# A change to a kernel

A Trainium2 kernel in Tile for eight cores. Each change is traced through the code before it is run; then its result is given, and at the end why.

## The inputs

From the reference program:

~~~python
kernel_name = 'mk_seq_preln_d1_jaxref_r8_8ba3ef'
~~~

The reference program's inputs, by name, type and shape, before any split over the cores:

~~~text
L0_attn_x: bfloat16 [4, 1024, 128]
L0_attn_Wq: bfloat16 [128, 128]
L0_attn_bq: bfloat16 [128]
L0_attn_Wk: bfloat16 [128, 128]
L0_attn_bk: bfloat16 [128]
L0_attn_Wv: bfloat16 [128, 128]
L0_attn_bv: bfloat16 [128]
L0_attn_Wo: bfloat16 [128, 128]
L0_attn_bo: bfloat16 [128]
L0_ffn_Wg: bfloat16 [128, 8]
L0_ffn_Ws1: bfloat16 [128, 256]
L0_ffn_Ws3: bfloat16 [128, 256]
L0_ffn_Ws2: bfloat16 [256, 128]
L0_ffn_We1: bfloat16 [8, 128, 256]
L0_ffn_We3: bfloat16 [8, 128, 256]
L0_ffn_We2: bfloat16 [8, 256, 128]
~~~

## The kernel

This version passes the check below.

~~~python
from contextlib import ExitStack
import ml_dtypes
import numpy as np
from concourse import bass, mybir
BF = mybir.dt.bfloat16
FH = mybir.dt.float16
F32 = mybir.dt.float32
ACT = mybir.ActivationFunctionType
ALU = mybir.AluOpType
ENG = mybir.EngineType
EPS = 1e-5
H, NS = 16, 4
MASKED = -60000.0
SCALE = 1.0 / float(np.sqrt(8.0))
def input_shard_spec():
    return {"L0_attn_x": (("core_a", "core_b"), None, None)}
def kernel(tc, ins, outs):
    nc = tc.nc
    out = outs[0]
    x = ins["L0_attn_x"]
    pid = nc.partition_id()
    par = nc.snap(pid & 1)
    k = np.arange(128)[:, None]
    i = np.arange(64)[None, :]
    masks = np.stack([np.where(k <= 2 * i + p, 0.0, MASKED) for p in range(2)], 0).astype(np.float16)
    mask_d = nc.inline_tensor(masks, name="causal_masks")
    hm = np.zeros((128, H, 128), np.float16)
    for h in range(H):
        hm[8 * h : 8 * h + 8, h, :] = 1.0
    hm_d = nc.inline_tensor(hm, name="head_masks")
    id_d = nc.inline_tensor(np.eye(128, dtype=ml_dtypes.bfloat16), name="ident")
    idh_d = nc.inline_tensor(np.eye(128, dtype=np.float16), name="ident_h")
    sel = np.zeros((8, 8, 128), np.float16)
    for e in range(8):
        sel[e, e, :] = 1.0
    sel_d = nc.inline_tensor(sel, name="expert_sel")
    with ExitStack() as st:
        cp = st.enter_context(tc.sbuf_pool(name="const", bufs=1))
        wk = st.enter_context(tc.sbuf_pool(name="work", bufs=2))
        pp = st.enter_context(tc.sbuf_pool(name="probs", bufs=8))
        sm = st.enter_context(tc.sbuf_pool(name="small", bufs=4))
        ff = st.enter_context(tc.sbuf_pool(name="ffn", bufs=4))
        psS = st.enter_context(tc.psum_pool(name="psS", bufs=2))
        psA = st.enter_context(tc.psum_pool(name="psA", bufs=1))
        psH = st.enter_context(tc.psum_pool(name="psH", bufs=2))
        x_sb = cp.tile([128, 8, 128], BF, name="x_sb")
        xv = x[0].rearrange("(s p) d -> p s d", p=128)
        ident = cp.tile([128, 128], BF, name="ident_sb")
        wraw = cp.tile([128, 4, 128], BF, name="wraw")
        bqk = cp.tile([128, 2], BF, name="bqk")
        hmask = cp.tile([128, H, 128], FH, name="hmask")
        bvo = cp.tile([128, 2, 128], BF, name="bvo")
        cmask = cp.tile([128, 64], FH, name="cmask")
        idh = cp.tile([128, 128], FH, name="idh")
        xq = cp.tile([128, NS, 128], BF, name="xq")
        wg = cp.tile([128, 8], BF, name="wg")
        esel = cp.tile([8, 8, 128], FH, name="esel")
        w1 = cp.tile([128, 9, 256], BF, name="w1")
        w3 = cp.tile([128, 9, 256], BF, name="w3")
        w2 = cp.tile([128, 9, 2, 128], BF, name="w2")
        def attn_in(nm):
            return ins["L0_attn_" + nm]
        def ffn_in(nm):
            return ins["L0_ffn_" + nm]
        nc.sync.dma_start(out=x_sb[:, 0:2, :], in_=xv[:, 0:2, :])
        nc.scalar.dma_start(out=ident[:], in_=id_d[:, :])
        nc.sync.dma_start(out=wraw[:, 0, :], in_=attn_in("Wq")[:, :])
        nc.scalar.dma_start(out=wraw[:, 1, :], in_=attn_in("Wk")[:, :])
        nc.sync.dma_start(out=idh[:], in_=idh_d[:, :])
        nc.sync.dma_start(out=bqk[:, 0:1], in_=attn_in("bq")[:, None])
        nc.sync.dma_start(out=bqk[:, 1:2], in_=attn_in("bk")[:, None])
        nc.sync.dma_start(out=hmask[:, 0:8, :], in_=hm_d[:, 0:8, :])
        nc.sync.dma_start(out=wraw[:, 2, :], in_=attn_in("Wv")[:, :])
        nc.sync.dma_start(out=bvo[:, 0, :], in_=attn_in("bv")[None, :].to_broadcast([128, 128]))
        nc.sync.dma_start(out=hmask[:, 8:16, :], in_=hm_d[:, 8:16, :])
        nc.sync.dma_start(out=x_sb[:, 2:8, :], in_=xv[:, 2:8, :])
        nc.sync.dma_start(out=wraw[:, 3, :], in_=attn_in("Wo")[:, :])
        nc.sync.dma_start(out=bvo[:, 1, :], in_=attn_in("bo")[None, :].to_broadcast([128, 128]))
        nc.gpsimd.dma_start(out=cmask[:], in_=mask_d[bass.ds(par, 1), :, :].rearrange("o k i -> (o k) i"))
        nc.gpsimd.dma_start(
            out=xq[:], in_=x[0].rearrange("(j p t) d -> p j t d", p=128, t=2)[:, :, bass.ds(par, 1), :].rearrange("p j t d -> p j (t d)")
        )
        nc.sync.dma_start(out=wg[:], in_=ffn_in("Wg")[:, :])
        nc.sync.dma_start(out=esel[:], in_=sel_d[:, :, :])
        nc.sync.dma_start(out=w1[:, 8, :], in_=ffn_in("Ws1")[:, :])
        nc.sync.dma_start(out=w3[:, 8, :], in_=ffn_in("Ws3")[:, :])
        nc.sync.dma_start(out=w2[:, 8], in_=ffn_in("Ws2").rearrange("(c f) d -> f c d", f=128))
        nc.sync.dma_start(out=w1[:, 0:8, :], in_=ffn_in("We1").rearrange("e d f -> d e f"))
        nc.sync.dma_start(out=w3[:, 0:8, :], in_=ffn_in("We3").rearrange("e d f -> d e f"))
        for c in range(2):
            nc.sync.dma_start(out=w2[:, 0:8, c, :], in_=ffn_in("We2").rearrange("e (c f) d -> c f e d", f=128)[c])
        nhalf = cp.tile([128, 8], F32, name="nhalf")
        vaug = cp.tile([128, 8, H, 9], BF, name="vaug")
        bqkf = cp.tile([128, 2], F32, name="bqkf")
        idf = cp.tile([128, 128], F32, name="idf")
        wT = cp.tile([128, 3, 128], BF, name="wT")
        woT = cp.tile([128, 128], F32, name="woT")
        epst = cp.tile([128, 1], F32, name="epst")
        xn = cp.tile([128, 8, 128], FH, name="xn")
        xT = cp.tile([128, 8, 128], FH, name="xT")
        kT = cp.tile([128, 8, 128], FH, name="kT")
        qm = [cp.tile([128, H, 128], FH, name=f"qm{j}") for j in range(NS)]
        mv = cp.tile([128, 8, 2], F32, name="mv")
        rstd = cp.tile([128, 8], F32, name="rstd")
        xb = cp.tile([128, NS, 128], F32, name="xb")
        osb = [cp.tile([128, 128], BF, name=f"osb{j}") for j in range(NS)]
        every = [cp.tile([128, 8, 128], BF, name=f"every{j}") for j in range(NS)]
        xTq = xT[:].rearrange("p s t -> p (s t)").rearrange("p (j i t) -> p j i t", j=NS, t=2)
        sched = tc.manual_schedule(engines={ENG.PE, ENG.Activation, ENG.DVE, ENG.Pool})
        st.enter_context(sched)
        def bn(src, mvt):
            stt = sm.tile([128, 6], F32, name="bnst")
            nc.vector.bn_stats(stt[:], src)
            nc.vector.bn_aggr(mvt, stt[:])
        def p_stats(j):
            for s in (2 * j, 2 * j + 1):
                bn(x_sb[:, s, :], mv[:, s, :])
        def p_rstd_pool(j):
            sl = slice(2 * j, 2 * j + 2)
            ve = sm.tile([128, 2], F32, name="ve")
            nc.vector.tensor_scalar_add(ve[:], mv[:, sl, 1], EPS)
            nc.gpsimd.tensor_tensor(rstd[:, sl], ve[:], nhalf[:, 0:2], ALU.pow)
        def p_xn(j, eng):
            for s in (2 * j, 2 * j + 1):
                eng.tensor_scalar(xn[:, s, :], x_sb[:, s, :], mv[:, s, 0:1], rstd[:, s : s + 1], ALU.subtract, ALU.mult)
        def p_xT(j):
            sl = slice(2 * j, 2 * j + 2)
            pt = psH.tile([128, 2, 128], FH, tag="hg", name="pt")
            for s in (2 * j, 2 * j + 1):
                nc.tensor.transpose(pt[:, s - 2 * j, :], xn[:, s, :], idh[:])
            nc.vector.tensor_copy(xT[:, sl, :], pt[:])
        def p_qk(j):
            sl = slice(2 * j, 2 * j + 2)
            pk = psH.tile([128, 512], F32, tag="hg", name="pk")
            nc.tensor.matmul(pk[:, 0:128], wT[:, 0, :], xTq[:, j, :, bass.ds(par, 1)], start=True, stop=True)
            nc.tensor.matmul(pk[:, 256:512], wT[:, 1, :], xT[:, sl, :], start=True, stop=True)
            q = wk.tile([128, 128], FH, name="q")
            nc.vector.tensor_scalar_add(q[:], pk[:, 0:128], bqkf[:, 0:1])
            kp = pk[:, 256:512].rearrange("p (s t) -> p s t", s=2)
            if j == 0:
                nc.scalar.activation(kT[:, sl, :], kp, ACT.Identity, bias=bqkf[:, 1:2])
            else:
                nc.vector.tensor_scalar_add(kT[:, sl, :], kp, bqkf[:, 1:2])
            n = 8 if j < 2 else 4
            eng = nc.vector if j < 2 else nc.gpsimd
            for g in range(0, H, n):
                eng.tensor_tensor(qm[j][:, g : g + n, :], q[:].unsqueeze(1).to_broadcast([128, n, 128]), hmask[:, g : g + n, :], ALU.mult)
        def p_v(j):
            pv_ = psH.tile([128, 2, 128], F32, tag="hg", name="pvp")
            for s in (2 * j, 2 * j + 1):
                nc.tensor.matmul(pv_[:, s - 2 * j, :], xT[:, s, :], wT[:, 2, :], start=True, stop=True)
            for s in (2 * j, 2 * j + 1):
                nc.vector.tensor_tensor(
                    vaug[:, s, :, 0:8],
                    pv_[:, s - 2 * j, :].rearrange("p (h d) -> p h d", h=H),
                    bvo[:, 0, :].rearrange("p (h d) -> p h d", h=H),
                    ALU.add,
                )
        units = []
        for j in range(NS):
            order = [2 * j, 2 * j + 1] + list(range(2 * j))
            for kb in order:
                if kb == 2 * j + 1:
                    units.append((j, kb, list(range(16)), 64))
                else:
                    units.append((j, kb, list(range(8)), 0))
                    units.append((j, kb, list(range(8, 16)), 0))
        n_u = len(units)
        s_tiles, p_tiles, pv_t = {}, {}, {}
        last_of = {j: max(u for u in range(n_u) if units[u][0] == j) for j in range(NS)}
        pv_left = {j: sum(len(un[2]) for un in units if un[0] == j) for j in range(NS)}
        pv_first = {j: True for j in range(NS)}
        def e_qk(u):
            j, kb, heads, c0 = units[u]
            n = len(heads)
            s = psS.tile([128, 1024], F32, tag="S", name="S")
            s_tiles[u] = s
            for g in range(2):
                hs = heads[g * n // 2 : (g + 1) * n // 2]
                m = kb >= 2 * j
                nc.tensor.matmul(
                    s[:, 512 * g : 512 * (g + 1)], kT[:, kb, :], qm[j][:, hs[0] : hs[-1] + 1, c0:128], start=True, stop=not m
                )
                if m:
                    sv = s[:, 512 * g : 512 * (g + 1)].rearrange("p (h q) -> p h q", h=n // 2)[:, :, 0:64]
                    nc.tensor.matmul(sv, idh[:], cmask[:].unsqueeze(1).to_broadcast([128, n // 2, 64]), start=False, stop=True)
        def e_exp(u):
            j, kb, heads, c0 = units[u]
            n, w = len(heads), 128 - c0
            p = pp.tile([128, n, w], BF, tag="P", name="P")
            p_tiles[u] = p
            nc.scalar.activation(p[:], s_tiles.pop(u)[:].rearrange("p (h q) -> p h q", h=n), ACT.Exp, scale=SCALE)
        def e_pv(u):
            j, kb, heads, c0 = units[u]
            if j not in pv_t:
                pv_t[j] = psA.tile([128, H, 9], F32, tag="pv", name="pv")
            p = p_tiles.pop(u)
            for a, h in enumerate(heads):
                pv_left[j] -= 1
                nc.tensor.matmul(
                    pv_t[j][c0:128, h, :], p[:, a, :], vaug[:, kb, h, :], start=pv_first[j], stop=pv_left[j] == 0, skip_group_check=True
                )
                pv_first[j] = False
        x1s, x2Ts, ys = {}, {}, {}
        def g_post(j, tail):
            pv = pv_t[j]
            rl = sm.tile([128, H], F32, name="rl")
            nc.vector.reciprocal(rl[:], pv[:, :, 8])
            a = wk.tile([128, H, 8], F32, name="a")
            nc.vector.tensor_tensor(a[:], pv[:, :, 0:8], rl[:].unsqueeze(2).to_broadcast([128, H, 8]), ALU.mult)
            yield
            pt = psH.tile([128, 128], F32, tag="hg", name="pat")
            nc.tensor.transpose(pt[:], a[:].rearrange("p h d -> p (h d)"), idf[:])
            aT = wk.tile([128, 128], F32, name="aT")
            nc.vector.tensor_copy(aT[:], pt[:])
            yield
            po = psH.tile([128, 128], F32, tag="hg", name="po")
            nc.tensor.matmul(po[:], aT[:], woT[:], start=True, stop=True)
            x1 = wk.tile([128, 128], F32, name="x1")
            x1s[j] = x1
            nc.vector.tensor_tensor(x1[:], po[:], xb[:, j, :], ALU.add)
            mv2 = sm.tile([128, 2], F32, name="mv2")
            bn(x1[:], mv2[:])
            ve = sm.tile([128, 1], F32, name="ve2")
            nc.vector.tensor_scalar_add(ve[:], mv2[:, 1:2], EPS)
            r2 = sm.tile([128, 1], F32, name="r2")
            nc.gpsimd.tensor_tensor(r2[:], ve[:], nhalf[:, 0:1], ALU.pow)
            yield
            xn2 = wk.tile([128, 128], FH, name="xn2")
            nc.vector.tensor_scalar(xn2[:], x1[:], mv2[:, 0:1], r2[:], ALU.subtract, ALU.mult)
            pt2 = psH.tile([128, 128], FH, tag="hg", name="pt2")
            nc.tensor.transpose(pt2[:], xn2[:], idh[:])
            x2T = wk.tile([128, 9, 128], FH, name="x2T")
            x2Ts[j] = x2T
            nc.vector.tensor_copy(x2T[:, 8, :], pt2[:])
            yield
            pg = psH.tile([128, 8], F32, tag="hg", name="pg")
            nc.tensor.matmul(pg[:], x2T[:, 8, :], wg[:], start=True, stop=True)
            th = sm.tile([128, 8], F32, name="th")
            nc.scalar.activation(th[:], pg[:], ACT.Tanh, scale=0.5)
            g = sm.tile([128, 8], F32, name="g")
            nc.vector.tensor_scalar(g[:], th[:], 0.5, 0.5, ALU.mult, ALU.add)
            m8 = sm.tile([128, 8], F32, name="m8")
            nc.vector.max(m8[:], g[:])
            den = sm.tile([128, 1], F32, name="den")
            nc.vector.tensor_tensor(den[:], m8[:, 0:1], m8[:, 1:2], ALU.add)
            nc.vector.memset(m8[:, 2:8], -1.0)
            rest = sm.tile([128, 8], F32, name="rest")
            nc.vector.match_replace(rest[:], m8[:], g[:], 0.0)
            rden = sm.tile([128, 1], F32, name="rden")
            nc.vector.reciprocal(rden[:], den[:])
            seln = sm.tile([128, 8], F32, name="seln")
            nc.vector.tensor_tensor(seln[:], g[:], rest[:], ALU.subtract)
            wgt = sm.tile([128, 8], FH, name="wgt")
            nc.vector.tensor_scalar(wgt[:], seln[:], rden[:], None, ALU.mult)
            yield
            if tail:
                yield from g_ffn_unit(j, 8, tail)
            pwt = psH.tile([8, 128], FH, tag="hg", name="pwt")
            nc.tensor.transpose(pwt[:], wgt[:], idh[:])
            wgT = sm.tile([8, 128], FH, name="wgT")
            nc.vector.tensor_copy(wgT[:], pwt[:])
            yield
            for c in range(2):
                pb = psH.tile([128, 4, 128], F32, tag="hg", name="pb")
                for e in range(4):
                    nc.tensor.matmul(pb[:, e, :], esel[:, 4 * c + e, :], wgT[:], start=True, stop=True)
                nc.vector.tensor_tensor(
                    x2T[:, 4 * c : 4 * c + 4, :], pb[:], x2T[:, 8, :].unsqueeze(1).to_broadcast([128, 4, 128]), ALU.mult
                )
                yield
        pend_w2 = []
        def flush_w2(keep=0):
            while len(pend_w2) > keep:
                pend_w2.pop(0)()
        def g_ffn_unit(j, e, tail):
            x2T = x2Ts[j]
            if e == 8:
                ys[j] = psA.tile([128, 128], F32, tag="y", name="y")
            y = ys[j]
            hg = psH.tile([128, 2, 2, 128], F32, tag="hg", name="hg")
            for f in range(2):
                nc.tensor.matmul(hg[:, 0, f, :], w1[:, e, 128 * f : 128 * f + 128], x2T[:, 8, :], start=True, stop=True)
            for f in range(2):
                nc.tensor.matmul(hg[:, 1, f, :], w3[:, e, 128 * f : 128 * f + 128], x2T[:, e, :], start=True, stop=True)
            b = ff.tile([128, 2, 128], BF, name="fb")
            if tail:
                a = ff.tile([128, 2, 128], BF, name="fa")
                nc.scalar.activation(a[:], hg[:, 0], ACT.Silu)
            else:
                t = ff.tile([128, 2, 128], BF, name="t")
                nc.scalar.activation(t[:], hg[:, 0], ACT.Tanh, scale=0.5)
                a = ff.tile([128, 2, 128], BF, name="fa")
                nc.vector.scalar_tensor_tensor(a[:], t[:], 1.0, hg[:, 0], ALU.add, ALU.mult)
            nc.vector.tensor_tensor(b[:], a[:], hg[:, 1], ALU.mult)
            flush_w2(1)
            def w2_mm():
                for f in range(2):
                    nc.tensor.matmul(y[:], b[:, f, :], w2[:, e, f, :], start=(e == 8 and f == 0), stop=(e == 7 and f == 1))
            pend_w2.append(w2_mm)
            yield
        def g_ffn(j, tail):
            for e in range(8) if tail else (8, 0, 1, 2, 3, 4, 5, 6, 7):
                yield from g_ffn_unit(j, e, tail)
            flush_w2()
            nc.vector.scalar_tensor_tensor(
                osb[j][:], ys[j][:], 1.0 / 3.0 if tail else 1.0 / 6.0, x1s[j][:], ALU.mult, ALU.add
            )
        ov = out.rearrange("b (j p t) d -> j p b t d", j=NS, t=2)
        def send(j):
            inc = cc.remote_dma_broadcast_einops(every[j][:], osb[j][:], remote_sem=cc.sems[j], repeat="R p f -> S p R f")
            cc.wait_inc(cc.sems[j], inc, acquire=[every[j][:]])
            nc.sync.dma_start(out=ov[j], in_=every[j][:].rearrange("p (b t) d -> p b t d", t=2))
        cc = st.enter_context(tc.collective(replica_groups=[list(range(8))], shared_outs=[e[:] for e in every], sems=NS))
        nc.gpsimd.memset(nhalf[:], -0.5)
        nc.gpsimd.memset(vaug[:, :, :, 8:9], 1.0)
        nc.vector.memset(epst[:], EPS)
        warm = cp.tile([128, 512], FH, name="warm")
        nc.vector.memset(warm[:], 0.0)
        wps = psA.tile([128, 512], F32, tag="y", name="wps")
        for _ in range(9):
            nc.tensor.matmul(wps[:], warm[:, 0:128], warm[:], start=True, stop=True)
        nc.gpsimd.tensor_copy(idf[:], ident[:])
        p_stats(0)
        sd = sm.tile([128, 2], F32, name="sd")
        nc.scalar.activation(sd[:], mv[:, 0:2, 1], ACT.Sqrt, bias=epst[:])
        nc.vector.reciprocal(rstd[:, 0:2], sd[:])
        pw = psH.tile([128, 2, 128], BF, tag="hg", name="pw")
        for n in range(2):
            nc.tensor.transpose(pw[:, n, :], wraw[:, n, :], ident[:])
        nc.scalar.copy(wT[:, 0:2, :], pw[:])
        nc.scalar.preload_act_table(ACT.Exp)
        p_xn(0, nc.vector)
        p_xT(0)
        nc.vector.tensor_copy(bqkf[:], bqk[:])
        p_qk(0)
        e_qk(0)
        pw2 = psH.tile([128, 2, 128], BF, tag="hg", name="pw2")
        for n in range(2):
            nc.tensor.transpose(pw2[:, n, :], wraw[:, 2 + n, :], ident[:])
        nc.vector.tensor_copy(wT[:, 2, :], pw2[:, 0, :])
        p_v(0)
        nc.vector.tensor_copy(woT[:], pw2[:, 1, :])
        for j in (1, 2, 3):
            p_stats(j)
            p_rstd_pool(j)
        for j in (1, 2, 3):
            p_xn(j, nc.gpsimd)
        def g_prologue():
            p_xT(1)
            p_qk(1)
            yield
            p_v(1)
            nc.gpsimd.tensor_tensor(xb[:], xq[:], bvo[:, 1, :].unsqueeze(1).to_broadcast([128, NS, 128]), ALU.add)
            yield
            for j in (2, 3):
                p_xT(j)
                yield
                p_qk(j)
                yield
                p_v(j)
                yield
        pros, posts, ffns = [g_prologue()], [], []
        def step(queue):
            while queue:
                if next(queue[0], "end") != "end":
                    return True
                queue.pop(0)
            return False
        def g_slot_post(j):
            yield from g_post(j, False)
            ffns.append(g_slot_ffn(j))
        def g_slot_ffn(j):
            yield from g_ffn(j, False)
            send(j)
        pend_pv = []
        for u in range(n_u):
            e_exp(u)
            if u + 1 < n_u:
                e_qk(u + 1)
            pend_pv.append((u + 1, u))
            step(ffns)
            for dl, v in sorted(pend_pv):
                if dl <= u:
                    e_pv(v)
                    pend_pv.remove((dl, v))
                    if pv_left[units[v][0]] == 0 and units[v][0] < NS - 1:
                        posts.append(g_slot_post(units[v][0]))
                        next(posts[-1])
            step(pros)
            step(posts)
        for dl, v in sorted(pend_pv):
            e_pv(v)
        while step(posts) or step(ffns):
            pass
        nc.scalar.preload_act_table_set("silu_and_others")
        for _ in g_post(NS - 1, True):
            pass
        for _ in g_ffn(NS - 1, True):
            pass
        send(NS - 1)
~~~

## The check

Each version is built for the chip and then run in the instruction-level simulator with its race detector on. The run must end, and the outputs must be finite and agree with the reference within bounds. A version can fail by a data race, a semaphore race, a deadlock, NaN or inf, wrong values, a read of memory that it has not written, or a refusal by the build. The simulator fills memory that was never written with NaN and refuses most reads of bytes that still belong to an earlier tile. Tile gives a tile its slot at its first write; tiles of one tag take their slots in the order in which the code first writes them, while other ready work may be reordered; a deadlock over slots is found when the kernel is built.

## Change 1, to the kernel above

~~~diff
--- before.py
+++ after.py
@@ -108,6 +108,7 @@
         xTq = xT[:].rearrange("p s t -> p (s t)").rearrange("p (j i t) -> p j i t", j=NS, t=2)
         sched = tc.manual_schedule(engines={ENG.PE, ENG.Activation, ENG.DVE, ENG.Pool})
         st.enter_context(sched)
+        qs = {}
         def bn(src, mvt):
             stt = sm.tile([128, 6], F32, name="bnst")
             nc.vector.bn_stats(stt[:], src)
@@ -135,16 +136,15 @@
             nc.tensor.matmul(pk[:, 0:128], wT[:, 0, :], xTq[:, j, :, bass.ds(par, 1)], start=True, stop=True)
             nc.tensor.matmul(pk[:, 256:512], wT[:, 1, :], xT[:, sl, :], start=True, stop=True)
             q = wk.tile([128, 128], FH, name="q")
+            qs[j] = q
             nc.vector.tensor_scalar_add(q[:], pk[:, 0:128], bqkf[:, 0:1])
             kp = pk[:, 256:512].rearrange("p (s t) -> p s t", s=2)
             if j == 0:
                 nc.scalar.activation(kT[:, sl, :], kp, ACT.Identity, bias=bqkf[:, 1:2])
             else:
                 nc.vector.tensor_scalar_add(kT[:, sl, :], kp, bqkf[:, 1:2])
-            n = 8 if j < 2 else 4
-            eng = nc.vector if j < 2 else nc.gpsimd
-            for g in range(0, H, n):
-                eng.tensor_tensor(qm[j][:, g : g + n, :], q[:].unsqueeze(1).to_broadcast([128, n, 128]), hmask[:, g : g + n, :], ALU.mult)
+        def p_qm(j, eng, h0, n):
+            eng.tensor_tensor(qm[j][:, h0 : h0 + n, :], qs[j][:].unsqueeze(1).to_broadcast([128, n, 128]), hmask[:, h0 : h0 + n, :], ALU.mult)
         def p_v(j):
             pv_ = psH.tile([128, 2, 128], F32, tag="hg", name="pvp")
             for s in (2 * j, 2 * j + 1):
@@ -202,7 +202,7 @@
                 )
                 pv_first[j] = False
         x1s, x2Ts, ys = {}, {}, {}
-        def g_post(j, tail):
+        def g_post(j):
             pv = pv_t[j]
             rl = sm.tile([128, H], F32, name="rl")
             nc.vector.reciprocal(rl[:], pv[:, :, 8])
@@ -234,17 +234,21 @@
             x2Ts[j] = x2T
             nc.vector.tensor_copy(x2T[:, 8, :], pt2[:])
             yield
+        def e_gate(j):
+            x2T = x2Ts[j]
             pg = psH.tile([128, 8], F32, tag="hg", name="pg")
             nc.tensor.matmul(pg[:], x2T[:, 8, :], wg[:], start=True, stop=True)
             th = sm.tile([128, 8], F32, name="th")
             nc.scalar.activation(th[:], pg[:], ACT.Tanh, scale=0.5)
+            return th
+        def e_topk(th):
             g = sm.tile([128, 8], F32, name="g")
             nc.vector.tensor_scalar(g[:], th[:], 0.5, 0.5, ALU.mult, ALU.add)
             m8 = sm.tile([128, 8], F32, name="m8")
             nc.vector.max(m8[:], g[:])
             den = sm.tile([128, 1], F32, name="den")
+            nc.vector.memset(m8[:, 2:8], -1.0)
             nc.vector.tensor_tensor(den[:], m8[:, 0:1], m8[:, 1:2], ALU.add)
-            nc.vector.memset(m8[:, 2:8], -1.0)
             rest = sm.tile([128, 8], F32, name="rest")
             nc.vector.match_replace(rest[:], m8[:], g[:], 0.0)
             rden = sm.tile([128, 1], F32, name="rden")
@@ -253,74 +257,131 @@
             nc.vector.tensor_tensor(seln[:], g[:], rest[:], ALU.subtract)
             wgt = sm.tile([128, 8], FH, name="wgt")
             nc.vector.tensor_scalar(wgt[:], seln[:], rden[:], None, ALU.mult)
-            yield
-            if tail:
-                yield from g_ffn_unit(j, 8, tail)
+            return wgt
+        def e_wgt(wgt):
             pwt = psH.tile([8, 128], FH, tag="hg", name="pwt")
             nc.tensor.transpose(pwt[:], wgt[:], idh[:])
             wgT = sm.tile([8, 128], FH, name="wgT")
             nc.vector.tensor_copy(wgT[:], pwt[:])
+            return wgT
+        def e_wx(j, wgT, c):
+            x2T = x2Ts[j]
+            pb = psH.tile([128, 4, 128], F32, tag="hg", name="pb")
+            for e in range(4):
+                nc.tensor.matmul(pb[:, e, :], esel[:, 4 * c + e, :], wgT[:], start=True, stop=True)
+            nc.vector.tensor_tensor(x2T[:, 4 * c : 4 * c + 4, :], pb[:], x2T[:, 8, :].unsqueeze(1).to_broadcast([128, 4, 128]), ALU.mult)
+        def g_route(j):
+            wgt = e_topk(e_gate(j))
+            yield
+            wgT = e_wgt(wgt)
             yield
             for c in range(2):
-                pb = psH.tile([128, 4, 128], F32, tag="hg", name="pb")
-                for e in range(4):
-                    nc.tensor.matmul(pb[:, e, :], esel[:, 4 * c + e, :], wgT[:], start=True, stop=True)
-                nc.vector.tensor_tensor(
-                    x2T[:, 4 * c : 4 * c + 4, :], pb[:], x2T[:, 8, :].unsqueeze(1).to_broadcast([128, 4, 128]), ALU.mult
-                )
+                e_wx(j, wgT, c)
                 yield
         pend_w2 = []
         def flush_w2(keep=0):
             while len(pend_w2) > keep:
                 pend_w2.pop(0)()
-        def g_ffn_unit(j, e, tail):
-            x2T = x2Ts[j]
+        def mm_h(o, j, e):
+            for f in range(2):
+                nc.tensor.matmul(o[:, f, :], w1[:, e, 128 * f : 128 * f + 128], x2Ts[j][:, 8, :], start=True, stop=True)
+        def mm_g(o, j, e):
+            for f in range(2):
+                nc.tensor.matmul(o[:, f, :], w3[:, e, 128 * f : 128 * f + 128], x2Ts[j][:, e, :], start=True, stop=True)
+        def mm_y(j, b, e):
+            for f in range(2):
+                nc.tensor.matmul(ys[j][:], b[:, f, :], w2[:, e, f, :], start=(e == 8 and f == 0), stop=(e == 7 and f == 1))
+        def g_ffn_unit(j, e):
             if e == 8:
                 ys[j] = psA.tile([128, 128], F32, tag="y", name="y")
-            y = ys[j]
             hg = psH.tile([128, 2, 2, 128], F32, tag="hg", name="hg")
-            for f in range(2):
-                nc.tensor.matmul(hg[:, 0, f, :], w1[:, e, 128 * f : 128 * f + 128], x2T[:, 8, :], start=True, stop=True)
-            for f in range(2):
-                nc.tensor.matmul(hg[:, 1, f, :], w3[:, e, 128 * f : 128 * f + 128], x2T[:, e, :], start=True, stop=True)
+            mm_h(hg[:, 0], j, e)
+            mm_g(hg[:, 1], j, e)
+            t = ff.tile([128, 2, 128], BF, name="t")
+            nc.scalar.activation(t[:], hg[:, 0], ACT.Tanh, scale=0.5)
+            a = ff.tile([128, 2, 128], BF, name="fa")
+            nc.vector.scalar_tensor_tensor(a[:], t[:], 1.0, hg[:, 0], ALU.add, ALU.mult)
             b = ff.tile([128, 2, 128], BF, name="fb")
-            if tail:
-                a = ff.tile([128, 2, 128], BF, name="fa")
-                nc.scalar.activation(a[:], hg[:, 0], ACT.Silu)
-            else:
-                t = ff.tile([128, 2, 128], BF, name="t")
-                nc.scalar.activation(t[:], hg[:, 0], ACT.Tanh, scale=0.5)
-                a = ff.tile([128, 2, 128], BF, name="fa")
-                nc.vector.scalar_tensor_tensor(a[:], t[:], 1.0, hg[:, 0], ALU.add, ALU.mult)
             nc.vector.tensor_tensor(b[:], a[:], hg[:, 1], ALU.mult)
             flush_w2(1)
-            def w2_mm():
-                for f in range(2):
-                    nc.tensor.matmul(y[:], b[:, f, :], w2[:, e, f, :], start=(e == 8 and f == 0), stop=(e == 7 and f == 1))
-            pend_w2.append(w2_mm)
-            yield
-        def g_ffn(j, tail):
-            for e in range(8) if tail else (8, 0, 1, 2, 3, 4, 5, 6, 7):
-                yield from g_ffn_unit(j, e, tail)
+            pend_w2.append(lambda: mm_y(j, b, e))
+            yield
+        def e_out(j, k):
+            nc.vector.scalar_tensor_tensor(osb[j][:], ys[j][:], k, x1s[j][:], ALU.mult, ALU.add)
+        def g_ffn(j):
+            for e in (8, 0, 1, 2, 3, 4, 5, 6, 7):
+                yield from g_ffn_unit(j, e)
             flush_w2()
-            nc.vector.scalar_tensor_tensor(
-                osb[j][:], ys[j][:], 1.0 / 3.0 if tail else 1.0 / 6.0, x1s[j][:], ALU.mult, ALU.add
-            )
+            e_out(j, 1.0 / 6.0)
+        def last_slot(j):
+            for _ in g_post(j):
+                pass
+            th = e_gate(j)
+            ys[j] = psA.tile([128, 128], F32, tag="y", name="y")
+            silu, prod = {}, {}
+            def e_silu(es, h):
+                silu[es] = ff.tile([128, len(es), 2, 128], BF, name="tsilu")
+                nc.scalar.activation(silu[es][:], h, ACT.Silu)
+            def e_prod(es, g):
+                prod[es] = ff.tile([128, len(es), 2, 128], BF, name="tprod")
+                nc.vector.tensor_tensor(prod[es][:], silu[es][:], g, ALU.mult)
+            def e_y(es):
+                for n, e in enumerate(es):
+                    mm_y(j, prod[es][:, n], e)
+            hg = psH.tile([128, 2, 1, 2, 128], F32, tag="hg", name="hg8")
+            mm_h(hg[:, 0, 0], j, 8)
+            mm_g(hg[:, 1, 0], j, 8)
+            pairs = ((0, 1), (2, 3), (4, 5), (6, 7))
+            h_t, g_t = {}, {}
+            def e_h(es):
+                if es[0] < 4:
+                    s = psS.tile([128, 2, 2, 2, 128], F32, tag="S", name="S")
+                    h_t[es], g_t[es] = s[:, 0], s[:, 1]
+                else:
+                    h_t[es] = psA.tile([128, 2, 2, 128], F32, tag="pv", name="h45")[:] if es[0] == 4 else psS.tile([128, 2, 2, 2, 128], F32, tag="S", name="S")[:, 0]
+                for n, e in enumerate(es):
+                    mm_h(h_t[es][:, n], j, e)
+                e_silu(es, h_t[es])
+            def e_g(es):
+                if es not in g_t:
+                    g_t[es] = psH.tile([128, 2, 2, 128], F32, tag="hg", name="g2")[:]
+                for n, e in enumerate(es):
+                    mm_g(g_t[es][:, n], j, e)
+                e_prod(es, g_t[es])
+            e_silu((8,), hg[:, 0])
+            for es in pairs[:3]:
+                e_h(es)
+            wgt = e_topk(th)
+            e_prod((8,), hg[:, 1])
+            wgT = e_wgt(wgt)
+            e_wx(j, wgT, 0)
+            e_wx(j, wgT, 1)
+            e_y((8,))
+            for n, es in enumerate(pairs):
+                e_g(es)
+                if n == 0:
+                    e_h(pairs[3])
+                if n > 0:
+                    e_y(pairs[n - 1])
+            e_y(pairs[3])
+            e_out(j, 1.0 / 3.0)
         ov = out.rearrange("b (j p t) d -> j p b t d", j=NS, t=2)
         def send(j):
             inc = cc.remote_dma_broadcast_einops(every[j][:], osb[j][:], remote_sem=cc.sems[j], repeat="R p f -> S p R f")
             cc.wait_inc(cc.sems[j], inc, acquire=[every[j][:]])
             nc.sync.dma_start(out=ov[j], in_=every[j][:].rearrange("p (b t) d -> p b t d", t=2))
         cc = st.enter_context(tc.collective(replica_groups=[list(range(8))], shared_outs=[e[:] for e in every], sems=NS))
+        warm = cp.tile([128, 512], FH, name="warm")
+        nc.vector.memset(warm[:], 0.0)
+        nc.vector.memset(epst[:], EPS)
         nc.gpsimd.memset(nhalf[:], -0.5)
         nc.gpsimd.memset(vaug[:, :, :, 8:9], 1.0)
-        nc.vector.memset(epst[:], EPS)
-        warm = cp.tile([128, 512], FH, name="warm")
-        nc.vector.memset(warm[:], 0.0)
+        nc.gpsimd.tensor_copy(idf[:], ident[:])
         wps = psA.tile([128, 512], F32, tag="y", name="wps")
-        for _ in range(9):
-            nc.tensor.matmul(wps[:], warm[:, 0:128], warm[:], start=True, stop=True)
-        nc.gpsimd.tensor_copy(idf[:], ident[:])
+        def warm_up(n):
+            for _ in range(n):
+                nc.tensor.matmul(wps[:], warm[:, 0:128], warm[:], start=True, stop=True)
+        warm_up(6)
         p_stats(0)
         sd = sm.tile([128, 2], F32, name="sd")
         nc.scalar.activation(sd[:], mv[:, 0:2, 1], ACT.Sqrt, bias=epst[:])
@@ -328,37 +389,59 @@
         pw = psH.tile([128, 2, 128], BF, tag="hg", name="pw")
         for n in range(2):
             nc.tensor.transpose(pw[:, n, :], wraw[:, n, :], ident[:])
+        warm_up(2)
         nc.scalar.copy(wT[:, 0:2, :], pw[:])
         nc.scalar.preload_act_table(ACT.Exp)
         p_xn(0, nc.vector)
+        nc.vector.tensor_copy(bqkf[:], bqk[:])
         p_xT(0)
-        nc.vector.tensor_copy(bqkf[:], bqk[:])
         p_qk(0)
+        p_qm(0, nc.vector, 0, 8)
         e_qk(0)
         pw2 = psH.tile([128, 2, 128], BF, tag="hg", name="pw2")
         for n in range(2):
             nc.tensor.transpose(pw2[:, n, :], wraw[:, 2 + n, :], ident[:])
-        nc.vector.tensor_copy(wT[:, 2, :], pw2[:, 0, :])
+        nc.scalar.copy(wT[:, 2, :], pw2[:, 0, :])
+        p_qm(0, nc.vector, 8, 8)
+        p_stats(1)
+        p_rstd_pool(1)
         p_v(0)
-        nc.vector.tensor_copy(woT[:], pw2[:, 1, :])
-        for j in (1, 2, 3):
-            p_stats(j)
-            p_rstd_pool(j)
-        for j in (1, 2, 3):
-            p_xn(j, nc.gpsimd)
+        p_xn(1, nc.vector)
+        nc.scalar.copy(woT[:], pw2[:, 1, :])
+        p_xT(1)
         def g_prologue():
-            p_xT(1)
             p_qk(1)
+            p_qm(1, nc.vector, 0, 8)
+            yield
+            p_stats(2)
+            p_rstd_pool(2)
+            p_qm(1, nc.vector, 8, 8)
             yield
             p_v(1)
+            p_xn(2, nc.vector)
+            yield
+            p_xT(2)
+            p_stats(3)
+            p_rstd_pool(3)
+            yield
+            p_qk(2)
+            p_qm(2, nc.gpsimd, 0, 4)
+            yield
+            p_qm(2, nc.gpsimd, 4, 4)
+            p_xn(3, nc.vector)
+            p_v(2)
+            yield
+            p_qm(2, nc.gpsimd, 8, 4)
+            p_xT(3)
+            yield
+            p_qm(2, nc.gpsimd, 12, 4)
+            p_qk(3)
+            yield
             nc.gpsimd.tensor_tensor(xb[:], xq[:], bvo[:, 1, :].unsqueeze(1).to_broadcast([128, NS, 128]), ALU.add)
-            yield
-            for j in (2, 3):
-                p_xT(j)
-                yield
-                p_qk(j)
-                yield
-                p_v(j)
+            p_v(3)
+            yield
+            for g in range(0, H, 4):
+                p_qm(3, nc.gpsimd, g, 4)
                 yield
         pros, posts, ffns = [g_prologue()], [], []
         def step(queue):
@@ -368,17 +451,18 @@
                 queue.pop(0)
             return False
         def g_slot_post(j):
-            yield from g_post(j, False)
+            yield from g_post(j)
+            yield from g_route(j)
             ffns.append(g_slot_ffn(j))
         def g_slot_ffn(j):
-            yield from g_ffn(j, False)
+            yield from g_ffn(j)
             send(j)
         pend_pv = []
         for u in range(n_u):
             e_exp(u)
             if u + 1 < n_u:
                 e_qk(u + 1)
-            pend_pv.append((u + 1, u))
+            pend_pv.append((u + (2 if u < 8 else 1), u))
             step(ffns)
             for dl, v in sorted(pend_pv):
                 if dl <= u:
@@ -386,7 +470,7 @@
                     pend_pv.remove((dl, v))
                     if pv_left[units[v][0]] == 0 and units[v][0] < NS - 1:
                         posts.append(g_slot_post(units[v][0]))
-                        next(posts[-1])
+                        step(posts)
             step(pros)
             step(posts)
         for dl, v in sorted(pend_pv):
@@ -394,8 +478,5 @@
         while step(posts) or step(ffns):
             pass
         nc.scalar.preload_act_table_set("silu_and_others")
-        for _ in g_post(NS - 1, True):
-            pass
-        for _ in g_ffn(NS - 1, True):
-            pass
+        last_slot(NS - 1)
         send(NS - 1)
~~~

### Trace

1. The diff in order.
 - `qs = {}`, and `qs[j] = q`. The `qm` products move from `p_qk` into `p_qm(j, eng, h0, n)`.
 - `g_post(j)` stops after `x2T[:, 8, :]`. Routing moves to `e_gate`, `e_topk`, `e_wgt`, `e_wx` and `g_route`. The `m8` memset moves above the `den` add.
 - `mm_h`, `mm_g`, `mm_y`, `e_out` are factored out of the FFN. `last_slot` is new, with PSUM tags `S`, `pv`, `hg`, `y` and ffn tiles `tsilu`, `tprod`.
 - The start-up order changes: warm-up is 6+2, the `wT` and `woT` copies go to ScalarE, and stats, xn and xT of j=1 come early.
 - `g_prologue` is cut into 13 pieces, and the `xb` write sits in the ninth.
 - The PV delay is 2 for u < 8, otherwise 1. `next(posts[-1])` becomes `step(posts)`.

2. Units. j=0 has 3 (u 0..2), j=1 has 7 (3..9), j=2 has 11 (10..20), j=3 has 15 (21..35). Each trip traces `e_exp(u)`, `e_qk(u + 1)`, `step(ffns)`, the due PVs, `step(pros)`, `step(posts)`, in that order.

3. PV order. Deadlines are (2,0), (3,1), (4,2), ... (9,7), (9,8), (10,9), (11,10). `sorted` keeps v ascending, so `pv_first[j]` falls on head 0 of a `c0 == 0` unit, with M=128. By the Trainium skill's page on PSUM, that start clears the bank over all four quadrants, and later matmuls overwrite and then add. The accumulation closes.

4. Does `step(posts)` advance the wrong post, so that `pv_t[j+1]` is written before `pv_t[j]` is read on the single `pv` slot? Post 0 is appended at u=4 and takes pieces 1 and 2 there, then one per trip, reaching piece 7 at u=9. At u=10 post 1 is appended and the in-loop step gives post 0 its piece 8. The trailing `step(posts)` ends post 0, pops it, and runs post 1's first piece, which reads `pv_t[1]`. `e_pv(10)`, the first write of `pv_t[2]`, is traced at u=11. Post 2 arrives at u=21, after post 1 ended at u=18. No slot cycle arises, though with no trip to spare.

5. Start-up reads. `p_qm(0, nc.vector, 0, 8)` precedes `e_qk(0)`. `p_qm(0, nc.vector, 8, 8)` precedes the loop, where `e_qk(1)` reads heads 8..15. `wT[:, 2]` is copied before `p_v(0)`. `pw2`'s last read, the `woT` copy, is traced before `p_xT(1)` and later `hg` tiles. ScalarE reading PSUM and writing SBUF is legal. `warm_up(2)` writes `wps` again, still long before `ys[0]`. These close.

6. Prologue pieces, one per trip:
 - u0: `p_qk(1)`, qm1 heads 0-7
 - u1: stats 2, qm1 heads 8-15
 - u2: `p_v(1)`, xn 2
 - u3: `p_xT(2)`, stats 3
 - u4: `p_qk(2)`, qm2 heads 0-3
 - u5: qm2 heads 4-7, xn 3, `p_v(2)`
 - u6: qm2 heads 8-11, `p_xT(3)`
 - u7: qm2 heads 12-15, `p_qk(3)`
 - u8: `xb`, `p_v(3)`
 - u9..u12: qm3

 For the attention operands, `e_qk(3)` is traced at u=2 and `e_qk(4)` at u=3, both after qm1. `e_pv(3)` at u=5 follows `p_v(1)` at u=2. `e_qk(10)` at u=9 follows qm2, and `e_qk(21)` at u=20 follows qm3. `q` has two `wk` slots; q3 reuses q1's, whose reads ended at u=1. All close.

7. Who writes `xb` before its first read? The only write is `nc.gpsimd.tensor_tensor(xb[:], xq[:], ...)`, now in the ninth piece, at u=8. The read is in `g_post`: `nc.vector.tensor_tensor(x1[:], po[:], xb[:, j, :], ALU.add)`, in its third piece. Post 0 is appended when `pv_left[0]` reaches 0, at `e_pv(2)`, whose deadline is 2+2 = 4. At u=4 the in-loop step traces piece 1 (`rl`, `a`), and the trailing `step(posts)` traces piece 2 (`pat`, `aT`). At u=5 the trailing step traces piece 3, which reads `xb[:, 0, :]`. That is three trips before the write.

8. Could a dependency rescue the read? Dependencies are recorded from access history as instructions are traced. At u=5 `xb` has no writer, so the VectorE add waits for nothing from Pool, and the later Pool write can only be ordered after the read. `manual_schedule` also covers DVE and Pool, so their issue keeps the written order. No DMA or memset fills `xb`; `xq` is a different tile. Before the change, `xb` was written in the second prologue piece (u=1), ahead of post 0. The read therefore touches a tile that has not been written, and that has not even received its slot by a first write.

9. `last_slot`, briefly. Each `S` tile is 1024 fp32 = two banks, `h45` is 512 fp32 = one bank, and `g2` is one bank, so the total stays 4+2+2 = 8 banks. The third `S` tile, for (6,7), follows `e_g((0, 1))`, whose product is the last read of the first. `e_prod((8,), hg[:, 1])`, the last read of `hg8`, is traced before `pb`. The fifth `tsilu` follows `e_prod((8,), ...)`, and the fifth `tprod` follows `e_y((8,))`. The Y accumulation starts at e=8, f=0 and stops at e=7, f=1. These close.

10. `e_topk`: the memset writes `m8[:, 2:8]` while `den` reads columns 0 and 1. They are disjoint, so the values are unchanged. The lambda in `g_ffn_unit` captures locals of its own generator frame, so `b` and `e` stay right.

11. Weighing. The one fault found is step 7's, and it holds on every schedule: slot 0's residual add reads `xb` before any write to it. Left to run, it would carry NaN into `x1` and on to the output, but the read itself comes first. The forecast is a failure by a read of memory never written.

Verdict before the run: it reads memory that it has not written, or goes out of bounds (chance of passing: 3 in 100).

### Result

The version read memory that it had not written, or went out of bounds.

~~~text
concourse.bass_interp.WorkerFailure: Worker process crashed during simulation: 1 (exit code 1), 2 (exit code 1), 3 (exit code 1), 4 (exit code 1), 5 (exit code 1), 6 (exit code 1), 7 (exit code 1), 8 (exit code 1)
Worker 1 raised RuntimeError: Attempt to read data for sbuf tensor xb_196 (id: 36) accessed memory that's uninitialized
(The other workers' errors are in this exception's `raised`, and on stderr.)
~~~

## Trying a fix

Step 7 found it: the message's `xb_196` is `xb`, whose only write stands in the ninth prologue piece, u=8, while slot 0's `x1` add reads it at u=5. The write must be traced earlier; the third piece, u=2, restores its former place after `p_v(1)`.

~~~diff
--- before.py
+++ after.py
@@ -419,4 +419,5 @@
             yield
             p_v(1)
+            nc.gpsimd.tensor_tensor(xb[:], xq[:], bvo[:, 1, :].unsqueeze(1).to_broadcast([128, NS, 128]), ALU.add)
             p_xn(2, nc.vector)
             yield
@@ -438,5 +439,4 @@
             p_qk(3)
             yield
-            nc.gpsimd.tensor_tensor(xb[:], xq[:], bvo[:, 1, :].unsqueeze(1).to_broadcast([128, NS, 128]), ALU.add)
             p_v(3)
             yield
~~~

The `xb` write at u=2 now precedes the first read at u=5, so the VectorE add waits for it. Its inputs `xq` and `bvo` are loaded by DMAs traced before the loop, and no tile or space is added. Pool handles it between the `rstd` operations of j=2 and j=3, which opens no cycle. A second fault could still hide in `last_slot`, but its bank, slot and accumulation counts close. A pass is likely. Chance of passing: 93 in 100.

The patched version passed the check.

The run confirms that the early write clears the uninitialized read, and that no second fault shows in the simulator; the patched version was not run on a chip. It is a cure: the same Pool add now feeds the VectorE add through a tracked dependency. Only the late placement of `xb` is given up. The second piece, at u=1, would serve as well.

## Why change 1 failed

The deciding rule, from the code and the failing run, is that a write traced after a read cannot feed it. Before the change, the second prologue piece wrote `xb` at u=1. Slot 0's third post piece came later, so the read had a writer to wait for.

A chip would be harmed too: by the code, nothing fills `xb` before slot 0's residual add, so leftover SBUF bytes would enter `x1` and the sent output (not run).

The trace in hindsight. The trace's forecast was right. Step 7 decided it and step 8 excluded another writer. Recounted, the 13 prologue pieces, the eight post pieces, the deadlines (9,7) and (9,8), post 1 first stepped at u=10 and the eight PSUM banks all hold. The failing run settles the `xb` read. The patched version keeps the `pv` hand-over of step 4 and the `last_slot` slots of step 9, so its pass supports those closures in the simulator.

To carry over. When a change reorders pieces of interleaved generators, count by loop trip where each one-time write now falls and compare it with the first trip that reads it from another generator, here `xb` between `g_prologue` and `g_post`.
